# A change to a kernel

A Trainium2 kernel in raw Bass. Each change is traced through the code before it is run; then its result is given, and at the end why.

## The inputs

From the reference program:

~~~python
kernel_name = 'mk_decoder_postln_d2_seqx_r4_8d17c4'
~~~

The reference program's inputs, by name, type and shape:

~~~text
x: float32 [8, 256, 256]
ctx_768: float32 [8, 256, 192]
mask_BxS_bf1: bool [8, 256]
mask_BxS2_bf1: bool [8, 256]
L0_attn_in_proj_w: float32 [1024, 256]
L0_attn_conv_w: float32 [512, 1, 4]
L0_attn_conv_b: float32 [512]
L0_attn_x_proj_w: float32 [33, 512]
L0_attn_dt_proj_w: float32 [512, 1]
L0_attn_dt_proj_b: float32 [512]
L0_attn_A_log: float32 [512, 16]
L0_attn_D: float32 [512]
L0_attn_out_proj_w: float32 [256, 512]
L0_xattn_Wq: float32 [256, 512]
L0_xattn_Wk: float32 [192, 512]
L0_xattn_Wv: float32 [192, 512]
L0_xattn_Wo: float32 [512, 256]
L0_xattn_bo: float32 [256]
L0_ffn_gate_w: float32 [16, 256]
L0_ffn_w1: float32 [16, 256, 1024]
L0_ffn_w2: float32 [16, 1024, 256]
L1_attn_ln1_scale: float32 [256]
L1_attn_ln1_bias: float32 [256]
L1_attn_wq: float32 [256, 16, 16]
L1_attn_wk: float32 [256, 16, 16]
L1_attn_wv: float32 [256, 16, 16]
L1_attn_wo: float32 [16, 16, 256]
L1_attn_ln2_scale: float32 [256]
L1_attn_ln2_bias: float32 [256]
L1_attn_w1: float32 [256, 1024]
L1_attn_b1: float32 [1024]
L1_attn_w2: float32 [1024, 256]
L1_attn_b2: float32 [256]
L1_xattn_Wq: float32 [256, 128]
L1_xattn_Wk: float32 [192, 128]
L1_xattn_Wv: float32 [192, 256]
L1_xattn_W_film_in: float32 [256, 512]
L1_xattn_b_film_in: float32 [512]
L1_xattn_W_film_out: float32 [256, 512]
L1_xattn_b_film_out: float32 [512]
L1_xattn_g_norm_in: float32 [256]
L1_xattn_b_norm_in: float32 [256]
L1_xattn_g_norm_out: float32 [256]
L1_xattn_b_norm_out: float32 [256]
L1_xattn_g_ffn: float32 [256]
L1_xattn_b_ffn: float32 [256]
L1_xattn_W1: float32 [256, 1024]
L1_xattn_b1: float32 [1024]
L1_xattn_W2: float32 [1024, 256]
L1_xattn_b2: float32 [256]
L1_xattn_log_dt: float32 [256]
L1_xattn_A_re: float32 [256, 64]
L1_xattn_A_im: float32 [256, 64]
L1_xattn_C_re: float32 [256, 64]
L1_xattn_C_im: float32 [256, 64]
L1_xattn_D_skip: float32 [256]
L1_xattn_mod_gate: float32 []
L1_ffn_w_q: float32 [256, 2048]
L1_ffn_bn_gamma: float32 [2048]
L1_ffn_bn_beta: float32 [2048]
L1_ffn_keys: float32 [8, 64, 2, 128]
L1_ffn_down_embed: float32 [4096, 256]
L1_ffn_up_embed: float32 [4096, 256]
~~~

## The kernel

This version passes the check below. Parts that the changes do not touch are left out, as marked.

~~~python
from contextlib import ExitStack, contextmanager
import numpy as np
import concourse.bass as bass
from concourse import mybir
P = 128
B, S, D = 8, 256, 256
T = B * S
NT = T // P
KD = D // P
G4 = 512
F32 = mybir.dt.float32
BF16 = mybir.dt.bfloat16
# ... lines 13 to 21 left out
        self.eng, self.sem, self.n, self.base = eng, sem, 0, 0
# ... lines 23 to 40 left out
class Stage:
# ... lines 42 to 49 left out
    def sb(self, name, shape, dt=F32):
        return self.ctx.enter_context(self.nc.sbuf_tensor(f"{self.name}_{name}", shape, dt))
    def ps(self, name, shape, dt=F32):
        return self.ctx.enter_context(self.nc.psum_tensor(f"{self.name}_{name}", shape, dt))
    def sem(self, name):
        self.semaphores.append(self.nc.alloc_semaphore(f"{self.name}_{name}"))
        return self.semaphores[-1]
# ... lines 57 to 70 left out
    def sb(self, name, shape, dt=F32):
        return self.buffers.enter_context(self.nc.sbuf_tensor(f"{self.name}_{name}", shape, dt, side="right"))
# ... lines 73 to 100 left out
def add_row(pool, x, row):
    return pool.tensor_tensor(x[:], x[:], row[:].rearrange("p (o d) -> p o d", o=1).to_broadcast([P, NT, D]), ALU.add)
def products(nc, name, jobs, loads, dve_only=False, ahead=(), beside=None):
    with Stage(nc, name) as st:
        BANKS = 8
        ring = st.ps("ring", [P, BANKS, 512])
# ... lines 107 to 154 left out
def copy_out(eng, out, product):
    if len(out.shape) == 3:
        product = product.rearrange("p (a b) -> p a b", a=out.shape[1])
    if eng.engine == mybir.EngineType.Activation:
        return eng.activation(out, product, ACT.Copy)
    return eng.tensor_copy(out, product)
def finish_norm(nc, name, X, XT, ident, residual, total=None, base=None, out=None, also=None, eps=EPS5,
# ... lines 162 to 166 left out
    with Stage(nc, name) as st:
        R = st.ps("R", [P, RB, 512])
        TP = st.ps("TP", [P, 2, 512])
# ... lines 170 to 181 left out
        with st.block() as block:
# ... lines 183 to 200 left out
            def _(v):
                ch = Chain(v, dve_chain)
                for t in range(NT + 1):
                    u = t - 1
                    if t < NT:
                        v.wait_ge(residual_ready, t + 1)
                        v.tensor_tensor(total(t), R[:, t % RB, 0:D], base(t), ALU.add).then_inc(residual_read, 1)
# ... lines 208 to 210 left out
                    if t < NT:
# ... lines 212 to 215 left out
                        if also:
                            added = ch.mark(v.tensor_tensor(also(t), also(t), total(t), ALU.add))
# ... lines 218 to 223 left out
            if affine is not None:
                @block.gpsimd
                def _(pool):
# ... lines 227 to 229 left out
                    for t in range(NT):
                        pool.wait_ge(normed, t + 1)
                        ch.link(pool.tensor_tensor(out(t), out(t), affine[:, 0, :], ALU.mult))
                        pool.tensor_tensor(out(t), out(t), affine[:, 1, :], ALU.add)
            @block.scalar
            def _(act):
                for t in range(NT + 2):
# ... lines 237 to 239 left out
                    if t >= 2 and XT is not None:
                        u = t - 2
                        act.wait_ge(turned, u + 1)
                        if scale is None:
                            act.activation(XT[:, :, u * P:(u + 1) * P], TP[:, u % 2, 0:D].rearrange("p (k n) -> p k n", k=KD),
                                           ACT.Copy).then_inc(turned_read, 1)
# ... lines 246 to 254 left out
        self.x, self.out, self.ident = x, out, ident
# ... lines 256 to 284 left out
def norm_only(nc, name, x, out, XT, ident, base=None, eps=EPS5, scale=None, bias=None, loads=None, ahead=(),
              beside=None, store=None):
    with Stage(nc, name) as st:
        TP = st.ps("TP", [P, 4, 512])
# ... lines 289 to 301 left out
        with st.block() as block:
            @block.sync
            def _(sp):
# ... lines 305 to 310 left out
                if store:
                    result, stored = store
                    tiles_out = result.rearrange("b (h p) d -> p (b h) d", p=P)
                    for g in range(NT // GT):
                        sp.wait_ge(normed_dve, (g + 1) * (GT - 1))
                        sp.wait_ge(normed_pool, g + 1)
                        tiles = slice(g * GT, (g + 1) * GT)
# ... lines 318 to 320 left out
            def _(v):
# ... lines 322 to 324 left out
                for g in range(NT // GT + 1):
                    if g < NT // GT:
                        tiles = slice(g * GT, (g + 1) * GT)
                        if base is not None:
                            ch.link(v.tensor_tensor(x[:, tiles, :], x[:, tiles, :], base[:, tiles, :], ALU.add))
# ... lines 330 to 337 left out
                    if g:
                        tiles = slice((g - 1) * GT, g * GT)
# ... lines 340 to 371 left out
            def _(act):
                if loads:
                    loads.wait(act)
                for g in range(NT // GT + 1):
                    if g < NT // GT:
                        tiles = slice(g * GT, (g + 1) * GT)
                        act.wait_ge(stats_ready, g + 1)
                        act.activation(RS[:, tiles], MV[:, tiles, 1], ACT.Sqrt, bias=ident[:, eps:eps + 1]).then_inc(std_ready, 1)
                    if g and XT is not None:
                        for t in range((g - 1) * GT, g * GT):
                            act.wait_ge(turned, t + 1)
                            tok = slice(t * P, (t + 1) * P)
                            if scale is None:
                                act.activation(XT[:, :, tok], TP[:, t % 4, 0:D].rearrange("p (k n) -> p k n", k=KD),
                                               ACT.Copy).then_inc(turned_read, 1)
                            else:
                                for k in range(KD):
                                    ins = act.activation(XT[:, k, tok], TP[:, t % 4, k * P:(k + 1) * P], ACT.Identity,
                                                         scale=scale[:, k:k + 1], bias=bias[:, k:k + 1])
                                ins.then_inc(turned_read, 1)
DI, DS, DC = 512, 16, 4
NCH = DI // P
HALF = T // 2
NPASS = NCH * 2
BF16_ONE = 0x3F80
def stage_mamba(nc, io, X, XT, ident, KF, inputs):
    with ExitStack() as outer:
        U = outer.enter_context(nc.sbuf_tensor("mamba_U", [P, NPASS, HALF], F32))
        WO = outer.enter_context(nc.sbuf_tensor("mamba_WO", [P, NCH, D], F32))
        with Stage(nc, "mamba") as st:
            DU = st.sb("DU", [P, NPASS, HALF])
            E = st.sb("E", [P, NPASS, HALF])
            BC = st.sb("BC", [96, T], BF16)
            WD = st.sb("WD", [P, NCH, P])
            WBC = st.sb("WBC", [P, NCH, 96])
            SEL = st.sb("SEL", [96, 2 * DS, P], BF16)
            CW = st.sb("CW", [P, NCH, DC])
            VEC = st.sb("VEC", [P, 4, NCH])
            AA = st.sb("AA", [P, NPASS, DS])
            DV = st.sb("DV", [P, NPASS])
            with Stage(nc, "mamba_in") as s2:
                W = s2.sb("W", [P, KD, 2 * DI])
                SIL = s2.sb("SIL", [P, 2, G4])
                CV = s2.sb("CV", [P, 2, G4])
                R1 = s2.sb("R1", [96, 2, G4])
                MID = s2.sb("MID", [96, G4], BF16)
                UP = s2.ps("UP", [P, 2, G4])
                ZP = s2.ps("ZP", [P, 2, G4])
                PP = s2.ps("PP", [P, G4])
                DP = s2.ps("DP", [P, G4])
# ... lines 422 to 433 left out
                NG = T // G4
                def group(buf, c, g):
                    return buf[:, 2 * c + g // 2, (g % 2) * G4:(g % 2 + 1) * G4]
                with s2.block() as block:
                    @block.sync
                    def _(sp):
# ... lines 440 to 443 left out
                        sp.dma_start(SEL[:].bitcast(mybir.dt.uint16), io["sel_bc"]).then_inc(loaded, 16)
# ... lines 445 to 453 left out
                    def _(pe):
                        pe.wait_ge(w_loaded, 16)
                        def project(g):
                            if g == 0:
                                pe.wait_ge(loaded, NLOAD)
                            pe.wait_ge(gated, (g + 1) * NCH)
                            if g:
                                pe.wait_ge(bc_read, g)
                                pe.wait_ge(exp_ready, g * NCH)
                            for dst, w, m in ((PP, WBC, 96), (DP, WD, P)):
                                for c in range(NCH):
                                    ins = pe.matmul(dst[0:m, :], w[:, c, :], group(U, c, g), start=(c == 0), stop=(c == NCH - 1))
                            ins.then_inc(proj_ready, 1)
                        for g in range(NG):
                            for c in range(NCH):
                                if c == 2 and g:
                                    project(g - 1)
                                n = g * NCH + c
# ... lines 472 to 474 left out
                                for dst, col in ((UP, c * P), (ZP, DI + c * P)):
                                    for k in range(KD):
                                        ins = pe.matmul(dst[:, n % 2, :], W[:, k, col:col + P], XT[:, k, g * G4:(g + 1) * G4],
# ... lines 478 to 481 left out
                    def _(act):
                        act.wait_ge(loaded, NLOAD)
                        act.activation(AA[:], AA[:], ACT.Exp).then_inc(a_exp, 1)
                        def steps(g):
                            act.wait_ge(proj_ready, g + 1)
                            for c in range(NCH):
                                act.activation(group(E, c, g), DP[:], ACT.Exp, scale=VEC[:, 1, c:c + 1],
                                               bias=VEC[:, 2, c:c + 1]).then_inc(exp_ready, 1)
                        for g in range(NG):
                            for c in range(NCH):
                                n = g * NCH + c
# ... lines 493 to 499 left out
                    @block.vector
                    def _(v):
                        ch = Chain(v, dve_chain)
                        v.wait_ge(loaded, NLOAD)
                        v.wait_ge(a_exp, 1)
                        ch.link(v.tensor_scalar(AA[:], AA[:], -1.0, -3e38, ALU.mult, ALU.max))
                        for h in range(2):
                            ch.link(v.tensor_copy(DV[:].rearrange("p (c h) -> p h c", h=2)[:, h], VEC[:, 3, :]))
                        def split_rows(g):
                            v.wait_ge(gated, (g + 1) * NCH)
                            v.wait_ge(proj_ready, g + 1)
                            bc = BC[:, g * G4:(g + 1) * G4]
                            ch.link(v.tensor_copy(bc, PP[0:96, :]))
                            ch.link(v.tensor_tensor(R1[:, 0, :], PP[0:96, :], bc, ALU.subtract))
                            v.sem_inc(bc_read, 1)
                            ch.link(v.tensor_copy(MID[:], R1[:, 0, :]))
                            ch.link(v.tensor_tensor(R1[:, 1, :], R1[:, 0, :], MID[:], ALU.subtract))
                            ch.link(v.tensor_copy(bc[32:64], MID[32:64, :]))
                            ch.link(v.tensor_copy(bc[64:96], R1[64:96, 1, :]))
                            for c in range(NCH):
                                v.wait_ge(exp_ready, g * NCH + c + 1)
                                ch.link(v.scalar_tensor_tensor(group(DU, c, g), group(E, c, g), 1.0, group(U, c, g), ALU.add, ALU.mult))
                        for g in range(NG):
                            for c in range(NCH):
                                n = g * NCH + c
                                v.wait_ge(uz_ready, n + 1)
                                cv = CV[:, n % 2, :]
                                ch.link(v.tensor_scalar(cv, UP[:, n % 2, :], CW[:, c, DC - 1:DC], VEC[:, 0, c:c + 1], ALU.mult, ALU.add))
                                for s in range(1, DC):
                                    o = cv.rearrange("p (b t) -> p b t", t=S)[:, :, s:]
                                    i = UP[:, n % 2, :].rearrange("p (b t) -> p b t", t=S)[:, :, 0:S - s]
                                    ch.link(v.scalar_tensor_tensor(o, i, CW[:, c, DC - 1 - s:DC - s], o, ALU.mult, ALU.add))
                                v.sem_inc(u_read, 1)
                                v.wait_ge(silu_ready, n + 1)
                                v.tensor_tensor(group(U, c, g), cv, SIL[:, n % 2, :], ALU.mult).then_inc(gated, 1)
                            if g:
                                split_rows(g - 1)
                        split_rows(NG - 1)
# ... lines 538 to 649 stand in the diff
            h, col = t // (NT // 2), (t % (NT // 2)) * P
            for c in range(NCH):
                ins = pe.matmul(out, U[:, 2 * c + h, col:col + P], WO[:, c, :], start=(c == 0), stop=(c == NCH - 1))
            return ins
        finish_norm(nc, "mamba_norm", X, XT, ident, out_product)
    return next_inputs
NHEAD, DH = 8, 64
INNER = NHEAD * DH
NIN = INNER // P
DCTX = 192
KC = [P, DCTX - P]
def load_context(io, CT):
    return [(CT[0:KC[k], k, :], io["ctxT"][k * P:k * P + KC[k], :]) for k in range(2)]
def load_split(W, src):
    return [(W[0:KC[k], k, :], src[k * P:k * P + KC[k], :]) for k in range(2)]
def xattn_inputs(nc, io):
    x = Inputs(nc, "xattn")
    x.CT = x.sb("CT", [P, 2, T])
    x.WQ = x.sb("WQ", [P, KD, INNER])
    x.WK = x.sb("WK", [P, 2, INNER])
    x.WV = x.sb("WV", [P, 2, INNER])
    x.pairs = load_context(io, x.CT) + load_split(x.WK, io["L0_xattn_Wk"]) + load_split(x.WV, io["L0_xattn_Wv"]) + [
        (x.WQ[:], io["L0_xattn_Wq"].rearrange("(k p) n -> p k n", p=P))]
    return x.ready()
def stage_xattn(nc, io, X, XT, ident, KF, inputs):
    with Stage(nc, "xa") as st:
        QT = st.sb("QT", [P, NIN, T])
        WO = st.sb("WO", [P, NIN, D])
        BO = st.sb("BO", [P, D])
        with Stage(nc, "xb") as s1:
            KT = s1.sb("KT", [P, NIN, T])
            V = s1.sb("V", [P, NT, INNER])
            CT, WQ, WK, WV = inputs.CT, inputs.WQ, inputs.WK, inputs.WV
            jobs = []
            for g in range(T // G4):
                tok = slice(g * G4, (g + 1) * G4)
                for c in range(NIN):
                    col = slice(c * P, (c + 1) * P)
                    jobs.append((QT[:, c, tok], [(WQ[:, k, col], XT[:, k, tok]) for k in range(KD)], copy_out))
                    jobs.append((KT[:, c, tok], [(WK[0:KC[k], k, col], CT[0:KC[k], k, tok]) for k in range(2)], copy_out))
# ... lines 690 to 692 left out
            products(nc, "xproj", jobs, inputs.loads, ahead=[out_loads])
            inputs.free()
# ... lines 695 to 700 left out
def attention(nc, ident, QT, KT, V, X, BO, out_loads):
    NU = B * NIN
    SCALE = float(DH) ** -0.5
    with Stage(nc, "attn") as st:
# ... lines 705 to 709 left out
        SC = st.ps("SC", [P, 2, 4, S])
        TP = st.ps("TP", [P, 2, 2, S])
        OT = st.ps("OT", [P, 2, 512])
# ... lines 713 to 723 left out
        with st.block() as block:
            @block.tensor
            def _(pe):
                def scores(m):
# ... lines 728 to 730 left out
                    for t in range(2):
                        for h in range(2):
                            r = slice(h * DH, (h + 1) * DH)
# ... lines 734 to 765 left out
            def _(act):
# ... lines 767 to 774 left out
                def out_copy(m):
                    act.wait_ge(out_ready, m + 1)
                    b, c = m // NIN, m % NIN
                    act.activation(QT[:, c, b * S:(b + 1) * S], OT[:, m % 2, 0:S], ACT.Copy).then_inc(out_copied, 1)
                exps(0)
                for m in range(NU):
# ... lines 781 to 785 left out
                    act.activation(PT[:, m % 2, 0], TP[:, 0], ACT.Copy).then_inc(turned_act, 1)
# ... lines 787 to 790 left out
            def _(pool):
                out_loads.wait(pool)
                add_row(pool, X, BO)
                for m in range(NU):
# ... lines 795 to 797 left out
                    pool.tensor_tensor(PN[:, m % 2], PR[:, m % 2], SM[:, m, :].rearrange("p (j o) -> p j o", o=1).to_broadcast([P, 4, S]),
# ... lines 799 to 821 left out
NE, HID = 16, 1024
CAP = int(1.25 * T / NE)
SLOTS = NE * CAP
HC_ = CAP // 2
# ... lines 826 to 833 left out
class S4dTables:
# ... lines 835 to 888 left out
    def exponents(self, v):
# ... lines 890 to 896 left out
        W = self.W
        v.tensor_scalar(W[:, 1, :], self.AI[:], 0.25, None, ALU.add)
        v.tensor_copy(W[:, 2, :], self.AI[:])
        ch.link(v.tensor_scalar(W[:, 3, :], self.AI[:], 0.5, None, ALU.mult))
        ch.link(v.tensor_scalar(W[:, 4:7, :], W[:, 1:4, :], MAGIC, None, ALU.add))
# ... lines 902 to 908 left out
    def factor_step(self, v, n):
        ch = self.small
        th, s1, s2, s3, t4, t5, er, ei, nr, ni, a2, t11 = (self.W[:, i, :] for i in range(12))
        Ar, Ai, Cr, Ci = (self.PAR[:, i, :] for i in range(1, 5))
        if n == 0:
            v.wait_ge(self.tanh_ready, 1)
            v.wait_ge(self.small_sines, 1)
            ch.link(v.tensor_scalar(t4, th, -1.0, 1.0, ALU.mult, ALU.add))
            ch.link(v.reciprocal(t4, t4))
            v.tensor_tensor(s3, s3, s3, ALU.mult)
            ch.link(v.scalar_tensor_tensor(t5, th, 2.0, t4, ALU.mult, ALU.mult))
            ch.link(v.tensor_tensor(er, t5, s1, ALU.mult))
            v.scalar_tensor_tensor(ei, t5, 1.0, s2, ALU.add, ALU.mult)
            ch.link(v.scalar_tensor_tensor(er, s3, -2.0, er, ALU.mult, ALU.add))
        elif n == 1:
            self.combine(v, nr, Cr, er, Ci, ei, ALU.subtract)
            self.combine(v, ni, Cr, ei, Ci, er, ALU.add)
            self.combine(v, a2, Ar, Ar, Ai, Ai, ALU.add)
        elif n == 2:
            ch.link(v.reciprocal(a2, a2))
            self.combine(v, er, nr, Ar, ni, Ai, ALU.add)
# ... lines 930 to 932 left out
    def gpsimd_program(self, pool):
        ch = Chain(pool, self.pool_chain)
        def wide(x):
            return x.rearrange("p (d o) -> p d o", o=1).to_broadcast([P, D, LO])
        for n, x in enumerate((self.UU, self.U2, self.VV)):
            pool.wait_ge(self.phases_ready, n + 1)
            ch.link(pool.tensor_scalar(self.TT[:], x[:], MAGIC, None, ALU.add))
# ... lines 940 to 950 left out
        pool.tensor_tensor(self.UU[:], self.UU[:], self.U2[:], ALU.add)
class Combine:
    BANKS = 4
    DB = 512 // LO
    def __init__(self, nc, st, io, tables, answers, FROM, WT, GA, KF):
# ... lines 956 to 959 left out
        self.KP = st.ps("KP", [P, self.BANKS, 512])
# ... lines 961 to 970 left out
    def add_answers(self, v, x, g):
        v.wait_ge(self.gathered[g], 16 * GT)
        for t in range(g * GT, (g + 1) * GT):
            ins = v.scalar_tensor_tensor(x[:, t, :], self.GA[:, t, :], self.WT[:, t:t + 1], x[:, t, :], ALU.mult, ALU.add)
# ... lines 975 to 980 left out
    def kernel_products(self, pe):
        for d in range(D):
            n, i = divmod(d, self.DB)
# ... lines 984 to 1005 left out
def stage_moe(nc, io, X, XT, ident, KF, inputs):
# ... lines 1007 to 1024 left out
def moe_route(nc, io, X, XT, ident, TO, FROM, WT, dispatch, first_loads):
    with Stage(nc, "route") as st:
# ... lines 1027 to 1042 left out
        LG = st.ps("LG", [P, NT, NE])
        CS = st.ps("CS", [P, NT, NE])
        loaded = st.sem("loaded")
        zero_ready = st.sem("zero_ready")
        zeroed = st.sem("zeroed")
# ... lines 1048 to 1055 left out
        with st.block() as block:
            @block.sync
            def _(sp):
# ... lines 1059 to 1063 left out
                sp.dma_start(dispatch[0:SLOTS, :].rearrange("(p r) d -> p (r d)", p=P), ZERO[:]).then_inc(zeroed, 16)
                first_loads.issue(sp)
            @block.tensor
            def _(pe):
# ... lines 1068 to 1073 left out
                for t in range(NT):
                    if t:
                        pe.matmul(CS[:, t, :], TRI[:, 1, :], RUN[:, 0, t, :], start=True, stop=False)
                    ins = pe.matmul(CS[:, t, :], TRI[:, 0, :], OH[:, t, :], start=(t == 0), stop=True)
# ... lines 1078 to 1085 left out
            def _(v):
# ... lines 1087 to 1098 left out
                ch.link(v.tensor_tensor(OH[:], EI[:].rearrange("p (o e) -> p o e", o=1).to_broadcast([P, NT, NE]),
                                        FI[:].rearrange("p (t o) -> p t o", o=1).to_broadcast([P, NT, NE]), ALU.is_equal))
# ... lines 1101 to 1103 left out
                for i in range(4):
                    d, old, new = 2 ** i, i % 2, (i + 1) % 2
                    v.tensor_copy(RUN[:, new, 1:1 + d, :], RUN[:, old, 1:1 + d, :])
                    ch.link(v.tensor_tensor(RUN[:, new, 1 + d:, :], RUN[:, old, 1 + d:, :], RUN[:, old, 1:NT - d, :], ALU.add))
                v.sem_inc(onehot_ready, 1)
                v.wait_ge(counted, 1)
                ch.link(v.tensor_tensor(OH[:], OH[:], CS[:], ALU.mult))
                ch.link(v.tensor_reduce(LOC[:], OH[:], AX_X, ALU.add))
                ch.link(v.tensor_scalar(LOC[:], LOC[:], 1.0, None, ALU.subtract))
                ch.link(v.tensor_scalar(KEEP[:], LOC[:], float(CAP), None, ALU.is_lt))
                ch.link(v.scalar_tensor_tensor(FI[:], FI[:], float(CAP), LOC[:], ALU.mult, ALU.add))
# ... lines 1115 to 1118 left out
                ch.link(v.tensor_tensor(FI[:], FI[:], TI[:], ALU.add))
# ... lines 1120 to 1124 left out
            def _(pool):
                pool.wait_ge(routed, 1)
                pool.wait_ge(zeroed, 16)
# ... lines 1128 to 1131 left out
def moe_experts(nc, io, ident, dispatch, answers, tables, W1, W2, first_loads):
    with Stage(nc, "experts") as st:
# ... lines 1134 to 1138 left out
        TP = st.ps("TP", [P, 512])
        HP = st.ps("HP", [P, 4, 512])
        YT = st.ps("YT", [P, 2, 512])
        YP = st.ps("YP", [HC_, 2, D])
# ... lines 1143 to 1154 left out
        with st.block() as block:
# ... lines 1156 to 1175 left out
            def _(pe):
# ... lines 1177 to 1185 left out
                def turn_back(e):
# ... lines 1187 to 1189 left out
                    for a in range(2):
                        for k in range(KD):
                            ins = pe.transpose(YP[:, a, k * P:(k + 1) * P], YS[:, e % 2, k, a * HC_:(a + 1) * HC_], ident[:, 0:P])
# ... lines 1193 to 1227 left out
            def _(act):
                tables.scalar_step(act, 0)
                for e in range(NE):
# ... lines 1231 to 1239 left out
                    act.activation(YS[:, e % 2].rearrange("p k n -> p (k n)"), YT[:, e % 2, 0:KD * CAP], ACT.Copy).then_inc(ys_copied, 1)
                    tables.scalar_step(act, e + 1)
            @block.vector
            def _(v):
# ... lines 1244 to 1248 left out
                def answers_out(e):
# ... lines 1250 to 1252 left out
                    v.tensor_copy(YE[:, e % 2], YP[:]).then_inc(y_copied, 1)
# ... lines 1254 to 1277 left out
def phi_out(v, out, product):
    return v.tensor_scalar(out, product, 0.0, PHI_EPS, ALU.max, ALU.add)
def mlp(nc, name, XT, W1, B1, HT, func, loads, base, B2, ahead):
    with Stage(nc, name) as st:
        ring = st.ps("ring", [P, 8, G4])
        ready = st.sem("ready")
        read = st.sem("read")
        steps = [(g, c) for g in range(T // G4) for c in range(NHID)]
        with st.block() as block:
            @block.tensor
            def _(pe):
                loads.wait(pe)
                for n, (g, c) in enumerate(steps):
                    if n >= 8:
                        pe.wait_ge(read, n - 7)
                    for k in range(KD):
                        ins = pe.matmul(ring[:, n % 8, :], W1[:, k, c * P:(c + 1) * P], XT[:, k, g * G4:(g + 1) * G4],
# ... lines 1295 to 1304 left out
            def _(act):
                loads.wait(act)
                for n, (g, c) in enumerate(steps):
                    act.wait_ge(ready, n + 1)
                    act.activation(HT[:, c, g * G4:(g + 1) * G4], ring[:, n % 8, :], func, bias=B1[:, 0, c:c + 1]).then_inc(read, 1)
# ... lines 1310 to 1315 left out
def stage_performer(nc, io, X, XT, ident, KF, inputs):
    with Stage(nc, "pf") as st:
# ... lines 1318 to 1326 left out
        with Stage(nc, "pg") as s1:
# ... lines 1328 to 1346 left out
            for g in range(T // G4):
                tok = slice(g * G4, (g + 1) * G4)
                for W, OUT in ((WQ, QT), (WK, KT)):
                    for c in range(LC):
                        jobs.append((OUT[:, c, tok], [(W[:, k, c * P:(c + 1) * P], XT[:, k, tok]) for k in range(KD)], phi_out))
# ... lines 1352 to 1372 left out
def turn_tiles(nc, name, Y, YT, ident):
    with Stage(nc, name) as st:
        TP = st.ps("TP", [P, 4, 512])
        turned = st.sem("turned")
        read = st.sem("read")
        with st.block() as block:
# ... lines 1379 to 1387 left out
            def _(act):
                for t in range(NT):
                    act.wait_ge(turned, t + 1)
                    act.activation(YT[:, :, t * P:(t + 1) * P], TP[:, t % 4, 0:D].rearrange("p (k n) -> p k n", k=KD), ACT.Copy).then_inc(read, 1)
def performer_core(nc, ident, QT, KT, VA, MASK, AO):
    NU = B * LC
    with Stage(nc, "pfcore") as st:
# ... lines 1395 to 1397 left out
        SC = st.ps("SC", [P, LHC, 512])
        OP = st.ps("OP", [P, 2, 512])
        TP = st.ps("TP", [P, 2, 512])
# ... lines 1401 to 1407 left out
        with st.block() as block:
            @block.tensor
            def _(pe):
# ... lines 1411 to 1417 left out
                def outs(m):
# ... lines 1419 to 1422 left out
                    for h in range(LHC):
                        hd = c * LHC + h
                        r = slice(h * LPAD, (h + 1) * LPAD)
# ... lines 1426 to 1428 left out
                for m in range(NU):
# ... lines 1430 to 1432 left out
                    for h in range(LHC):
                        r = slice(h * LPAD, h * LPAD + LD)
# ... lines 1435 to 1447 left out
            def _(act):
                for m in range(NU):
# ... lines 1450 to 1452 left out
                    act.activation(OS[:, m % 2, :], OP[:, m % 2, 0:S], ACT.Copy).then_inc(out_copied, 1)
            @block.vector
            def _(v):
                ch = Chain(v, dve_chain)
                def norm(m):
# ... lines 1458 to 1461 left out
                    for a in range(2):
                        ch.link(v.tensor_tensor(AO[:, 2 * b + a, c * LHC * LD:(c + 1) * LHC * LD].rearrange("p (h d) -> p h d", h=LHC),
                                                tp[:, a, :, 0:LD], RD[:, a, :].rearrange("p (h o) -> p h o", o=1).to_broadcast([P, LHC, LD]),
                                                ALU.mult))
                    v.sem_inc(normed, 1)
                for m in range(NU):
# ... lines 1468 to 1472 left out
                    tri = MASK[:, 0:1, :].to_broadcast([P, LHC, P])
# ... lines 1474 to 1483 left out
def stage_s4d(nc, io, X, XT, ident, KF, inputs):
    with Stage(nc, "s4") as st:
# ... lines 1486 to 1491 left out
        with Stage(nc, "s5") as s1:
            CTT = s1.sb("CTT", [P, KD, T])
            topk_attention(nc, io, X, XT, ident, CTT, Z, FO, conv_loads, inputs)
# ... lines 1495 to 1524 left out
def topk_attention(nc, io, X, XT, ident, CTT, Z, FO, conv_loads, inputs):
    with Stage(nc, "tk") as st:
# ... lines 1527 to 1540 left out
        CT, WQ, WK, WV, M8 = inputs.CT, inputs.WQ, inputs.WK, inputs.WV, inputs.M8
        with Stage(nc, "tl") as s2:
            jobs = []
            for g in range(T // G4):
                tok = slice(g * G4, (g + 1) * G4)
                jobs.append((QT[:, tok], [(WQ[:, k, :], XT[:, k, tok]) for k in range(KD)], copy_out))
                jobs.append((KT[:, tok], [(WK[0:KC[k], k, :], CT[0:KC[k], k, tok]) for k in range(2)], copy_out))
            for t in range(NT):
                jobs.append((V[:, t, :], [(CT[0:KC[k], k, t * P:(t + 1) * P], WV[0:KC[k], k, :]) for k in range(2)], copy_out))
            products(nc, "tkproj", jobs, inputs.loads, ahead=[film_loads], beside=NormBeside(nc, s2, X, Z, ident))
# ... lines 1551 to 1585 left out
        with st.block() as block:
# ... lines 1587 to 1637 left out
            def _(pool):
# ... lines 1639 to 1641 left out
                def mask(n):
                    pool.wait_ge(scores_read, n + 1)
                    b = n // 2
                    pool.tensor_tensor(SS[:, n % 2], SS[:, n % 2], MB[:, b * S:(b + 1) * S].rearrange("p (o q) -> p o q", o=1).to_broadcast([P, XH, S]),
                                       ALU.add).then_inc(masked, 1)
                def film(n):
# ... lines 1648 to 1651 left out
                    pool.tensor_tensor(Z[:, n, :], Z[:, n, :], FI[:, n % 2, D:2 * D], ALU.add).then_inc(updated, 1)
# ... lines 1653 to 1658 left out
            def _(act):
                def film(n):
# ... lines 1661 to 1665 left out
                    act.activation(FO[:, n, :], FP[:, 1, :], ACT.Copy, scale=GATE[:]).then_inc(film_read, 1)
                def scale(n):
# ... lines 1668 to 1671 left out
                    act.activation(SS[:, n % 2], SC[:, :, 0:S], ACT.Copy, scale=float(XD) ** -0.5).then_inc(scores_read, 1)
                film_loads.wait(act)
                scale(0)
                for n in range(NT):
# ... lines 1676 to 1688 left out
                    act.activation(AT[:, n % 2], TP[:, n % 2, 0, :].rearrange("p (k q) -> p k q", k=2), ACT.Copy).then_inc(turned_read, 1)
# ... lines 1690 to 1692 left out
            def _(v):
                ch = Chain(v, dve_chain)
                def pooled_out(n):
                    v.wait_ge(pooled, n + 1)
                    tok = slice(n * P, (n + 1) * P)
                    v.tensor_tensor(CTT[:, :, tok], TP[:, n % 2, 1, :].rearrange("p (c q) -> p c q", c=KD),
                                    TM[:, tok].rearrange("p (o q) -> p o q", o=1).to_broadcast([P, KD, P]), ALU.mult).then_inc(pooled_read, 1)
# ... lines 1700 to 1732 left out
def s4d_convolve(nc, DFT, INV, SK, KF, X, Z, FO, loads):
    NP = B // 2
    with Stage(nc, "cv") as st:
# ... lines 1736 to 1739 left out
        YP = st.ps("YP", [P, 2, 2, D])
# ... lines 1741 to 1746 left out
        y_read = st.sem("y_read")
# ... lines 1748 to 1750 left out
        with st.block() as block:
# ... lines 1752 to 1754 left out
            def _(pe):
# ... lines 1756 to 1765 left out
                for pr in range(NP):
# ... lines 1767 to 1769 left out
                    for h in range(2):
                        if pr:
                            pe.wait_ge(y_read, 2 * (pr - 1) + h + 1)
# ... lines 1773 to 1776 left out
            def _(pool):
                ch = Chain(pool, pool_chain)
                loads.wait(pool)
                for pr in range(NP):
                    if pr >= 2:
                        pool.wait_ge(y_ready, 2 * (pr - 1))
                    for ft in range(2):
                        pool.wait_ge(prod_ready, 2 * pr + ft + 1)
                        ch.link(pool.tensor_tensor(YF[:, pr % 2, 2 * ft], MM[:, 0], MM[:, 1], ALU.subtract))
                        pool.tensor_tensor(YF[:, pr % 2, 2 * ft + 1], MM[:, 2], MM[:, 3], ALU.add).then_inc(prod_used, 1)
                    if pr:
                        pool.wait_ge(y_read, 2 * pr)
# ... lines 1789 to 1791 left out
            def _(v):
# ... lines 1793 to 1806 left out
                for pr in range(NP):
# ... lines 1808 to 1810 left out
                    for h in range(2):
# ... lines 1812 to 1816 left out
                        v.sem_inc(y_read, 1)
# ... lines 1818 to 1820 left out
PH, PK, NK = 8, 8, 64
# ... lines 1822 to 1825 left out
UNIT = 32
# ... lines 1827 to 1845 left out
def peer_sides(nc, XT, ident, SV, IV, expert_loads, inputs):
    with Stage(nc, "sides") as st:
# ... lines 1848 to 1865 left out
        with st.block() as block:
# ... lines 1867 to 1870 left out
            def _(pe):
# ... lines 1872 to 1879 left out
                inputs.loads.wait(pe)
# ... lines 1881 to 1902 left out
            def _(v):
# ... lines 1904 to 1915 left out
                inputs.loads.wait(v)
# ... lines 1917 to 1934 left out
def peer_experts(nc, io, X, XT, ident, SV, IV, DOWN, UP, expert_loads):
    NB = T // BLK
    UB = BLK // UNIT
    NU = NB * UB
    NP = J2 // 2
    PU = NP // UB
    TB = BLK // P
    N = TB * PH
    TURN_AT, EXP_AT = 5, 2
    RING = NP + 2
# ... lines 1945 to 1948 left out
    with Stage(nc, "ex") as st:
# ... lines 1950 to 1956 left out
        AB = st.sb("AB", [P, 3, N * PK], U32)
# ... lines 1958 to 1984 left out
        with st.block() as block:
# ... lines 1986 to 2045 left out
            def _(act):
                for b in range(NB):
                    for q in range(NP):
# ... lines 2049 to 2056 left out
                        if q == TURN_AT * PU + PU - 1:
                            n = turn_place(b, 0)
                            act.wait_ge(hidden, n + 1)
                            act.activation(KEYS[:, b % 2, 0:2, :], HP[:, n % 2], ACT.Copy).then_inc(hidden_read, 1)
                            act.wait_ge(hidden, n + 2)
                            act.activation(KEYS[:, b % 2, 2, :], HP[:, (n + 1) % 2, 0, :], ACT.Copy).then_inc(hidden_read, 1)
            @block.gpsimd
            def _(pool):
                for b in range(NB):
                    if b:
                        pool.wait_ge(hits_read, b)
                    for a in range(TB):
# ... lines 2069 to 2071 left out
                        pool.tensor_tensor(AS[:, a], sx, sy, ALU.add).then_inc(summed, 1)
# ... lines 2073 to 2080 left out
            def _(v):
                ch = Chain(v, dve_chain)
                def answer_out(v, m):
                    v.wait_ge(out_ready, m + 1)
                    v.tensor_tensor(X[:, m, :], X[:, m, :], OP[:, m % 2, 0:D], ALU.add).then_inc(out_read, 1)
                def sides(n):
                    b, tok = n // UB, slice(n % UB * UNIT, (n % UB + 1) * UNIT)
# ... lines 2088 to 2097 left out
                def pick(b, a):
# ... lines 2099 to 2106 left out
                    if a == TB - 1:
                        v.tensor_tensor(PR[:], TV[:], TV[:, :, 0:1].to_broadcast([P, N, PK]), ALU.subtract).then_inc(picked, 1)
# ... lines 2109 to 2149 left out
                for n in range(NU):
# ... lines 2151 to 2154 left out
                    v.wait_ge(hidden_read, (b + 1) * RING)
# ... lines 2156 to 2163 left out
FIRST_INPUTS = {stage_xattn: xattn_inputs, stage_s4d: topk_inputs, stage_peer: sides_inputs}
# ... lines 2165 to 2170 left out
def build(nc, io, out, stages=None):
    with nc.sbuf_tensor("X", [P, NT, D], F32) as X, nc.sbuf_tensor("XT", [P, KD, T], F32) as XT, \
            nc.sbuf_tensor("ident", [P, NI], F32) as ident, ExitStack() as until_peer:
        KF = until_peer.enter_context(nc.sbuf_tensor("KF", [P, NF, D], F32))
        stored = nc.alloc_semaphore("stored")
        stages = STAGES if stages is None else stages
        stage_load(nc, io, X, XT, ident, with_x=stage_mamba not in stages)
        inputs = None
        for stage in stages:
            if stage is stage_peer:
                until_peer.close()
            if inputs is None and stage in FIRST_INPUTS:
                inputs = FIRST_INPUTS[stage](nc, io)
                issue_inputs(nc, inputs)
            inputs = stage(nc, io, X, XT, ident, KF, inputs)
# ... lines 2186 to 2275 left out
~~~

## The check

Each version is built for the chip and then run in the instruction-level simulator with its race detector on. The run must end, and the outputs must be finite and agree with the reference within bounds. A version can fail by a data race, a semaphore race, a deadlock, NaN or inf, wrong values, a read of memory that it has not written, or a refusal by the build. The simulator fills memory that was never written with NaN and refuses most reads of bytes that still belong to an earlier tile.

## Change 1, to the kernel above

~~~diff
--- before.py
+++ after.py
@@ -538,112 +538,140 @@
             next_inputs = xattn_inputs(nc, io)
             with Stage(nc, "scan") as s3:
                 NROW = (T // G4) * DS
-                N = NROW * NCH
-                RING = 3
-                AB = s3.sb("AB", [P, 2, G4])
-                BU = s3.sb("BU", [P, RING, G4])
-                H = s3.sb("H", [P, RING, G4])
+                NPAIR = NROW * 2
+                RING = 4
+                FROM_POOL = NCH - 1
+                H = s3.sb("H", [P, RING, 2, G4])
                 CS = s3.sb("CS", [P, 2, G4])
-                HC = s3.sb("HC", [P, RING, G4])
+                BS = s3.sb("BS", [P, 2, G4])
+                BU = XT[:].rearrange("p k t -> p (k t)").rearrange("p (r c t) -> p r c t", r=2, c=NCH)
+                AB = s3.ps("AB", [P, 2, G4])
                 YP = s3.ps("YP", [P, NCH, G4])
-                BP = s3.ps("BP", [P, 2, G4])
-                CP = s3.ps("CP", [P, 2, G4])
+                BP = s3.ps("BP", [P, G4])
+                CP = s3.ps("CP", [P, G4])
                 zeroed = s3.sem("zeroed")
                 b_ready = s3.sem("b_ready")
                 c_ready = s3.sem("c_ready")
+                b_copied = s3.sem("b_copied")
+                c_copied = s3.sem("c_copied")
                 decay_ready = s3.sem("decay_ready")
-                c_copied = s3.sem("c_copied")
-                bu_ready = s3.sem("bu_ready")
+                bu_dve = s3.sem("bu_dve")
+                bu_pool = s3.sem("bu_pool")
                 h_ready = s3.sem("h_ready")
                 hc_ready = s3.sem("hc_ready")
                 y_added = s3.sem("y_added")
                 y_read = s3.sem("y_read")
-                def at(n):
-                    r, c = divmod(n, NCH)
-                    return r, r // DS, r % DS, c
-                def tokens(buf, c, g):
-                    return buf[:, 2 * c + g // 2, (g % 2) * G4:(g % 2 + 1) * G4]
+                def tokens(buf, cs, g):
+                    return buf[:].rearrange("p (c q) t -> p c q t", q=2)[:, cs, g // 2, (g % 2) * G4:(g % 2 + 1) * G4]
                 def later(x):
                     return x.rearrange("p (b t) -> p b t", t=S)[:, :, 1:]
+                def over(x, n):
+                    return x.rearrange("p (o t) -> p o t", o=1).to_broadcast([P, n, G4])
                 with s3.block() as block:
                     @block.sync
                     def _(sp):
                         next_inputs.loads.issue(sp)
                     @block.gpsimd
                     def _(pool):
-                        pool.memset(AB[:], 0.0).then_inc(zeroed, 1)
-                        for n in range(N):
-                            r, g, s, c = at(n)
-                            pool.wait_ge(h_ready, n + 1)
-                            if c == 0:
-                                pool.wait_ge(c_copied, r + 1)
-                            if n >= RING:
-                                pool.wait_ge(y_added, n - RING + 1)
-                            pool.tensor_tensor(HC[:, n % RING, :], H[:, n % RING, :], CS[:, r % 2, :], ALU.mult).then_inc(hc_ready, 1)
+                        def last_input(r):
+                            pool.wait_ge(b_copied, r + 1)
+                            if r >= 2:
+                                pool.wait_ge(h_ready, NCH * (r - 1))
+                            pool.tensor_tensor(BU[:, r % 2, FROM_POOL], tokens(DU, FROM_POOL, r // DS), BS[:, r % 2], ALU.mult).then_inc(bu_pool, 1)
+                        last_input(0)
+                        for m in range(NPAIR):
+                            r = m // 2
+                            pool.wait_ge(h_ready, 2 * (m + 1))
+                            pool.wait_ge(c_copied, r + 1)
+                            pool.tensor_tensor(H[:, m % RING], H[:, m % RING], over(CS[:, r % 2], 2), ALU.mult).then_inc(hc_ready, 1)
+                            if m % 2 == 0 and r + 1 < NROW:
+                                last_input(r + 1)
                     @block.tensor
                     def _(pe):
                         def spread(r):
                             g, s = divmod(r, DS)
-                            if r >= 2:
-                                pe.wait_ge(bu_ready, NCH * (r - 1))
                             tok = slice(g * G4, (g + 1) * G4)
-                            pe.matmul(BP[:, r % 2, :], SEL[:, s, :], BC[:, tok], start=True, stop=True).then_inc(b_ready, 1)
-                            if r >= 2:
-                                pe.wait_ge(c_copied, r - 1)
-                            pe.matmul(CP[:, r % 2, :], SEL[:, DS + s, :], BC[:, tok], start=True, stop=True).then_inc(c_ready, 1)
-                        spread(0)
-                        spread(1)
-                        for n in range(N):
-                            r, g, s, c = at(n)
-                            if c == NCH - 1 and r + 2 < NROW:
-                                spread(r + 2)
-                            pe.wait_ge(hc_ready, n + 1)
-                            if g and s == 0:
-                                pe.wait_ge(y_read, (g - 1) * NCH + c + 1)
-                            pe.matmul(YP[:, c, :], ident[:, 0:P], HC[:, n % RING, :], start=(s == 0), stop=(s == DS - 1)).then_inc(y_added, 1)
+                            if r:
+                                pe.wait_ge(bu_dve, 2 * r)
+                            pe.matmul(BP[:], SEL[:, s, :], BC[:, tok], start=True, stop=True).then_inc(b_ready, 1)
+                            if r:
+                                pe.wait_ge(c_copied, r)
+                            pe.matmul(CP[:], SEL[:, DS + s, :], BC[:, tok], start=True, stop=True).then_inc(c_ready, 1)
+                        for r in range(3):
+                            spread(r)
+                        for m in range(NPAIR):
+                            r = m // 2
+                            g, s = divmod(r, DS)
+                            pe.wait_ge(hc_ready, m + 1)
+                            for i in range(2):
+                                c = 2 * (m % 2) + i
+                                if g and s == 0:
+                                    pe.wait_ge(y_read, (g - 1) * NCH + c + 1)
+                                ins = pe.matmul(YP[:, c, :], ident[:, 0:P], H[:, m % RING, i], start=(s == 0), stop=(s == DS - 1))
+                            ins.then_inc(y_added, 1)
+                            if m % 2 == 1 and r + 3 < NROW:
+                                spread(r + 3)
                     @block.scalar
                     def _(act):
                         def copy_c(r):
                             act.wait_ge(c_ready, r + 1)
                             if r >= 2:
-                                act.wait_ge(hc_ready, NCH * (r - 1))
-                            act.activation(CS[:, r % 2, :], CP[:, r % 2, :], ACT.Copy).then_inc(c_copied, 1)
+                                act.wait_ge(hc_ready, 2 * (r - 1))
+                            act.activation(CS[:, r % 2, :], CP[:], ACT.Copy).then_inc(c_copied, 1)
+                        def copy_b(r):
+                            act.wait_ge(b_ready, r + 1)
+                            if r >= 2:
+                                act.wait_ge(bu_pool, r - 1)
+                            act.activation(BS[:, r % 2, :], BP[:], ACT.Copy).then_inc(b_copied, 1)
+                        copy_b(0)
+                        copy_c(0)
+                        copy_b(1)
                         act.wait_ge(zeroed, 1)
-                        copy_c(0)
-                        for n in range(N):
-                            r, g, s, c = at(n)
+                        for n in range(NROW * NCH):
+                            r, c = divmod(n, NCH)
+                            g, s = divmod(r, DS)
                             if n >= 2:
                                 act.wait_ge(h_ready, n - 1)
                             act.activation(later(AB[:, n % 2, :]), later(tokens(E, c, g)), ACT.Exp, scale=AA[:, 2 * c, s:s + 1],
                                            bias=AA[:, 2 * c, s:s + 1]).then_inc(decay_ready, 1)
-                            if c == NCH - 2 and r + 1 < NROW:
+                            if c == 3 and r + 2 < NROW:
+                                copy_b(r + 2)
+                            if c == 2 and r + 1 < NROW:
                                 copy_c(r + 1)
                     @block.vector
                     def _(v):
-                        def inputs(n):
-                            r, g, s, c = at(n)
-                            if c == 0:
-                                v.wait_ge(b_ready, r + 1)
-                            if n >= RING:
-                                v.wait_ge(h_ready, n - RING + 1)
-                            v.tensor_tensor(BU[:, n % RING, :], tokens(DU, c, g), BP[:, r % 2, :], ALU.mult).then_inc(bu_ready, 1)
+                        def inputs(r, half):
+                            g = r // DS
+                            cs = slice(0, 2) if half == 0 else slice(2, FROM_POOL)
+                            v.wait_ge(b_copied, r + 1)
+                            if r >= 2:
+                                v.wait_ge(h_ready, NCH * (r - 1))
+                            v.tensor_tensor(BU[:, r % 2, cs], tokens(DU, cs, g), over(BP[:], cs.stop - cs.start), ALU.mult).then_inc(bu_dve, 1)
                         def y_out(g, c):
-                            v.wait_ge(y_added, ((g + 1) * DS - 1) * NCH + c + 1)
+                            v.wait_ge(y_added, 2 * ((g + 1) * DS - 1) + c // 2 + 1)
                             u = tokens(U, c, g)
                             v.scalar_tensor_tensor(u, u, DV[:, 2 * c:2 * c + 1], YP[:, c, :], ALU.mult, ALU.add).then_inc(y_read, 1)
-                        inputs(0)
-                        for n in range(N):
-                            r, g, s, c = at(n)
-                            if n + 1 < N:
-                                inputs(n + 1)
-                            v.wait_ge(bu_ready, n + 1)
-                            v.wait_ge(decay_ready, n + 1)
-                            if n >= RING:
-                                v.wait_ge(hc_ready, n - RING + 1)
-                            v.tensor_tensor_scan(H[:, n % RING, :], AB[:, n % 2, :], BU[:, n % RING, :], 0.0, ALU.mult, ALU.add).then_inc(h_ready, 1)
-                            k = n - g * DS * NCH - 1
-                            if g and 0 <= k < NCH:
-                                y_out(g - 1, k)
+                        v.memset(AB[:], 0.0).then_inc(zeroed, 1)
+                        for half in range(2):
+                            inputs(0, half)
+                        for m in range(NPAIR):
+                            r, half = divmod(m, 2)
+                            g, s = divmod(r, DS)
+                            if r + 1 < NROW:
+                                inputs(r + 1, half)
+                            if m >= RING:
+                                v.wait_ge(y_added, m - RING + 1)
+                            for i in range(2):
+                                c, n = 2 * half + i, 2 * m + i
+                                if c == FROM_POOL:
+                                    v.wait_ge(bu_pool, r + 1)
+                                else:
+                                    v.wait_ge(bu_dve, 2 * r + half + 1)
+                                v.wait_ge(decay_ready, n + 1)
+                                v.tensor_tensor_scan(H[:, m % RING, i], AB[:, n % 2, :], BU[:, r % 2, c], 0.0, ALU.mult, ALU.add).then_inc(h_ready, 1)
+                            if g and s < 2 and m % (2 * DS) in (1, 2):
+                                for c in range(2 * (m % (2 * DS) - 1), 2 * (m % (2 * DS))):
+                                    y_out(g - 1, c)
                         for c in range(NCH):
                             y_out(T // G4 - 1, c)
         def out_product(pe, t, out):
~~~

### Trace

1. The hunk, in order.
   - Buffers: `AB` moves from SBUF to PSUM. `BP` and `CP` shrink to one bank each. `H` becomes `[P, 4, 2, G4]`, and `HC` goes, because the product is now made in place. `BS` is new. `BU` becomes a view of `XT`.
   - Semaphores: `bu_ready` splits into `bu_dve` and `bu_pool`; `b_copied` is new.
   - Helpers: `tokens` accepts a slice; `over` broadcasts.
   - Pool: `last_input` makes chunk 3, and products with C go by pairs.
   - PE: `spread` runs three rows ahead, and `y_added` counts pairs.
   - ACT: `copy_b` is added.
   - DVE: the `AB` memset, `inputs(r, half)`, scans by pairs, and `y_out` at two places per group.

2. Shapes and space. `XT` holds KD*T = 4096 fp32 per partition, and `r=2, c=4, t=512` is 4096, so the view is exact. SBUF for the stage goes from 26 KiB to 16+4+4 = 24 KiB. PSUM is AB 2 + YP 4 + BP 1 + CP 1 = 8 banks; the `mamba_in` stage with UP, ZP, PP and DP is a closed sibling scope. `tokens(DU, slice(0,2), g)` is `[P,2,512]`, matching `BU[:, r%2, 0:2]` and `over(BP[:], 2)`. Half 1 gives `slice(2,3)`, with 1 in every place. `over(CS[:, r % 2], 2)` matches `H[:, m % RING]`. No mismatch.

3. Operand legality. Pool touches BU, DU, BS, H and CS, all SBUF. The DVE input product has one PSUM input (BP); the scan has one (AB). `y_out` has one (YP). ACT writes AB as fp32. The Trainium skill allows VectorE at most one PSUM tensor input and 4-byte writes to PSUM, and both hold here. All operands start at partition 0.

4. Is anyone still using XT? The last printed reads are `project`'s neighbours, `XT[:, k, g*G4:...]` in the previous stage's block, which has ended. `finish_norm` refills XT only after the scan. The scan reads from BU only what `inputs` and `last_input` wrote: chunks 0 and 1, then 2, then 3, all four per row. No unwritten bytes there.

5. AB. Columns 0 and 256 of each bank must stay zero: `v.memset(AB[:], 0.0)` covers both banks, and ACT waits `zeroed` before writing only `later(...)`. ACT at n waits `h_ready >= n-1`, meaning scan n-2 is complete, so its bank n%2 is idle. The scan waits `decay_ready >= n+1`. ACT write and DVE read therefore meet only in different banks. Memset to scan on DVE is ordered through ACT.

6. BP has two readers and one writer. Could ACT and DVE read the bank together? DVE waits `b_copied >= r+1`, incremented when copy_b(r) completes, and copy_b(r+1) needs `b_ready >= r+2`. PE's spread(r+1) waits `bu_dve >= 2(r+1)`, which is both halves of row r. Those halves waited on b_copied, so PE's write is behind ACT's read too, although PE never waits on `b_copied` itself. Three engines, one at a time.

   CP: PE waits `c_copied >= r`, and ACT waits `c_ready >= r+1`.

7. SBUF reuse.
   - BS: copy_b(r) waits `bu_pool >= r-1`, so last_input(r-2) is done; parity agrees.
   - CS: copy_c(r) waits `hc_ready >= 2(r-1)`, meaning pairs 0..2r-3, rows through r-2.
   - BU: both writers wait `h_ready >= 4(r-1)`, the scans of row r-2.
   - H: scan of pair m waits `y_added >= m-3`, so pair m-4 has been consumed by PE, whose `hc_ready` wait came after Pool's in-place product. Pool waits `h_ready >= 2(m+1)`.

   BU written and read on DVE: c=0,1 wait `bu_dve >= 2r+1`, c=2 waits `2r+2`, and c=3 waits `bu_pool >= r+1`. The same-engine read-after-write that the Trainium skill warns about is covered by a semaphore.

8. Deadlock at the start. PE spread(0) runs; ACT does copy_b(0) and copy_c(0). DVE does the memset and inputs(0,0), (0,1), so bu_dve = 2. PE spread(1) then passes, with c_copied = 1. ACT does copy_b(1), then n=0 and n=1.
   DVE m=0: inputs(1,0) with b_copied 2, then scans 0 and 1. At m=1, inputs(1,1) makes bu_dve 4, releasing the BP half of spread(2). Its CP half needs c_copied 2, given by copy_c(1) after ACT's n=2, which needs only h_ready 1. ACT n=3 needs h_ready 2, then copy_b(2) needs b_ready 3 and bu_pool 1, both met. Scans 2 and 3 run. Start clears.

9. Middle trip. PE's spread(r+3), after m=2r+1, needs bu_dve 2r+6, from inputs(r+2,1) at the head of DVE m=2r+3. Before it, DVE m=2r+2 needs y_added 2r-1; PE has already finished 2r+2 pairs. That input needs copy_b(r+2), done at the end of ACT row r, which needs spread(r+2) from the previous PE turn. Its slot wait, bu_pool r+1, comes from last_input(r), issued after Pool m=2r-2. No cycle. At the end the guards `r + 3`, `r + 2` and `r + 1 < NROW` each stop at row 63.

10. Group edge, g=1. PE m=32 waits y_read 1 and 2; DVE gives them after the scans of m=33, where m%32 = 1 yields c=0,1. These wait y_added 2*15+0+1 = 31, i.e. pair 30. DVE m=33 itself needs only y_added 30.
    PE m=33 waits y_read 3 and 4, from DVE m=34, which waits y_added 32, all before PE m=32. DVE m=34 needs b_copied 19 (copy_b(18)), whose spread(18) sits after PE m=31 and needs bu_dve 36, given at the head of DVE m=33. Its CP half needs c_copied 18, from ACT row 16, with hc_ready 32 already due. DVE m=36 needs y_added 33, after PE m=32. All pass. Each y_out reads its own YP bank after its last matmul, and PE restarts that bank only after y_read. The last group waits 2*63+c//2+1 = 127 or 128 of 128 increments.

11. Numbers. For each row s, chunk c and pair slot i, PE adds `H[:, m % RING, i]` into `YP[:, c]` with c = 2(m%2)+i, start at s==0 and stop at s==15, each chunk in its own bank so no group clears another's bits. Decay uses `AA[:, 2*c, s]` as before. BS is an fp32 copy of BP, so chunk 3 gets the same factor. Each semaphore has increments from one engine only.

12. Forecast. No fault was found. The riskiest new access is the single BP bank written by PE while ACT and DVE both read it; it is closed by `pe.wait_ge(bu_dve, 2 * r)` together with DVE's `v.wait_ge(b_copied, r + 1)`. The remaining doubt is in left-out allocation lines and in the XT alias. The version is expected to pass.

Verdict before the run: it passes the check (chance of passing: 90 in 100).

### Result

The version passed the check. It also gave the right result on a Trainium2 chip.

## Why change 1 passed

A near version failed with a data race:

~~~text
PsumBankConflict: PSUM bank conflict (core 0): Activation READ(scan_BP) and the earlier DVE READ(scan_BP) both use PSUM bank 6, partitions 0-31, and nothing orders them: the earlier instruction is DVE instruction #126 and engine Activation is only synchronized with DVE instructions through #123.
Prior Instruction I-2811 : DVE TensorTensor wait:S[scan_b_ready]>=1 out=[dt.float32@XT_set+1024:[[4096, 128], [1, 512]]] in=[dt.float32@mamba_DU_set+4096:[[8192, 128], [1, 512]], dt.float32@scan_BP_set:[[512, 128], [1, 512]]] op=AluOpType.mult  update:S[scan_bu_dve]++1
[cut]
~~~

From that version to this one:

~~~diff
--- before.py
+++ after.py
@@ -594,5 +594,4 @@
                             if r:
                                 pe.wait_ge(bu_dve, 2 * r)
-                                pe.wait_ge(b_copied, r)
                             pe.matmul(BP[:], SEL[:, s, :], BC[:, tok], start=True, stop=True).then_inc(b_ready, 1)
                             if r:
@@ -627,4 +626,5 @@
                         copy_b(0)
                         copy_c(0)
+                        copy_b(1)
                         act.wait_ge(zeroed, 1)
                         for n in range(NROW * NCH):
@@ -635,6 +635,6 @@
                             act.activation(later(AB[:, n % 2, :]), later(tokens(E, c, g)), ACT.Exp, scale=AA[:, 2 * c, s:s + 1],
                                            bias=AA[:, 2 * c, s:s + 1]).then_inc(decay_ready, 1)
-                            if c == 1 and r + 1 < NROW:
-                                copy_b(r + 1)
+                            if c == 3 and r + 2 < NROW:
+                                copy_b(r + 2)
                             if c == 2 and r + 1 < NROW:
                                 copy_c(r + 1)
@@ -644,5 +644,5 @@
                             g = r // DS
                             cs = slice(0, 2) if half == 0 else slice(2, FROM_POOL)
-                            v.wait_ge(b_ready, r + 1)
+                            v.wait_ge(b_copied, r + 1)
                             if r >= 2:
                                 v.wait_ge(h_ready, NCH * (r - 1))
~~~

The easiest break is PSUM bank `BP`. PE writes it, ACT copies it into `BS`, and DVE multiplies straight from it through `over(BP[:], cs.stop - cs.start)`. Both readers depend on the same PE write, so without a further wait ACT and DVE may read the bank together.

In this version `v.wait_ge(b_copied, r + 1)` holds DVE until `copy_b(r)` has completed. PE's `pe.wait_ge(bu_dve, 2 * r)` then covers both readers, since each DVE half of a row came after ACT's copy. That is why the removed `pe.wait_ge(b_copied, r)` is not missed.

The near version had `v.wait_ge(b_ready, r + 1)` there. Its message shows this: I-2811 waits `S[scan_b_ready]>=1`, reads `scan_BP` and writes `XT_set+1024`, which is chunk 2 of row 0. The ACT read is likely `copy_b(0)`, as a later copy would follow a PE write that waits on `bu_dve`. ACT was synchronized only through #123, while I-2811 is #126.

The deciding rule is that no two engines may use one bank and quadrant at once, two reads included. The message states it, and the Trainium skill's PSUM page agrees, adding an error and mostly wrong data on silicon. The near version on a chip: not run.

The trace in hindsight. The forecast was right. Step 6 decided it: it asked whether ACT and DVE could read `BP` together and closed that with `b_copied >= r+1`, then saw that `bu_dve >= 2(r+1)` puts PE's next write behind ACT's read too. The near version fails at exactly that pair.

Recounted and confirmed: 26 to 24 KiB of SBUF, 8 PSUM banks, `bu_dve` 36 from `inputs(17, 1)` at m=33, `b_copied` 19 at m=34, and 127 or 128 of 128 `y_added`.

Step 4 on `XT` rested partly on left-out lines, as step 12 admitted about the alias and the allocation. The result settles both: the build had room, the simulator found no fault, and the chip gave the right output.

To carry over. When an engine reads a PSUM bank that another engine also copies out, check that one reader waits for the other's completion and not only for the matmul. Then check that the next matmul's wait covers both readers.
